# A change to a kernel

A Trainium2 kernel in raw Bass. Each change is traced through the code before it is run; then its result is given, and at the end why.

## The inputs

From the reference program:

~~~python
kernel_name = 'mk_audio_tower_d2_tok_audfeat512_r4_ba1c73'
~~~

The reference program's inputs, by name, type and shape:

~~~text
x: float32 [32, 750, 64]
L0_tok_W: float32 [1024, 128]
L0_tok_b: float32 [128]
L0_tok_gamma: float32 [128]
L0_tok_beta: float32 [128]
L0_attn_A_log: float32 [128, 16]
L0_attn_ln_gamma: float32 [128]
L0_attn_ln_beta: float32 [128]
L0_attn_delta_W: float32 [128, 1]
L0_attn_delta_b: float32 [1]
L0_attn_B_W: float32 [128, 2048]
L0_attn_B_b: float32 [2048]
L0_attn_C_W: float32 [128, 2048]
L0_attn_C_b: float32 [2048]
L0_attn_D_W: float32 [128, 128]
L0_attn_D_b: float32 [128]
L0_attn_D_scale: float32 [128]
L0_attn_key_W: float32 [128, 64]
L0_attn_key_b: float32 [64]
L0_attn_recall_W: float32 [64, 128]
L0_attn_recall_b: float32 [128]
L0_attn_gate_W: float32 [128, 1]
L0_attn_gate_b: float32 [1]
L0_attn_M: float32 [64, 64]
L0_ffn_w_gating: float32 [128, 6]
L0_ffn_gamma: float32 [128]
L0_ffn_w1: float32 [6, 128, 512]
L0_ffn_w2: float32 [6, 512, 128]
L1_attn_qkv_w: float32 [384, 128]
L1_attn_qkv_b: float32 [384]
L1_attn_rpb: float32 [16, 13]
L1_attn_proj_w: float32 [128, 128]
L1_attn_proj_b: float32 [128]
L1_ffn_router_w: float32 [11, 128]
L1_ffn_W1: float32 [6, 128, 341]
L1_ffn_b1: float32 [6, 341]
L1_ffn_W2: float32 [6, 341, 128]
L1_ffn_b2: float32 [6, 128]
~~~

## The kernel

This version passes the check below. Parts that the changes do not touch are left out, as marked.

~~~python
import math
from contextlib import ExitStack
import concourse.bass as bass
from concourse import mybir
def audio_tower(nc, t, out):
    f32 = mybir.dt.float32
    f32r = mybir.dt.float32r
    ALU = mybir.AluOpType
    ACT = mybir.ActivationFunctionType
    AX = mybir.AxisListType.X
    B, L, D = out.shape
    CB = 4
    NCH = B // CB
    NP = NCH // 2
    CT = CB * L
    TOK = B * L
    G = L + 1
    NS = 16
    NE = 6
# ... lines 20 to 26 left out
    K = 7
    HEADS = 16
    OH = K * HEADS
    NPART = 11
    LG0 = 400
    TS = 128
    NTILE = (TOK + NE * (TS - 1)) // TS
    NTILE += NTILE % 2
    NTHR = -(-TOK // TS)
# ... lines 36 to 43 stand in the diff
    NH = NCH // HB
    names = [("tok_b", 1), ("ln_gamma", 1), ("ln_beta", 1), ("D_b", 1), ("D_scale", 1),
             ("recall_b", 1), ("ffn_gamma", 1), ("qkv_b", 3), ("A_log", NS), ("B_b", NS),
             ("C_b", NS), ("b1", 2 * NE), ("delta_b", 1), ("gate_b", 1), ("rpb_mid", 1)]
    at, NCOL = {}, 0
# ... lines 49 to 52 left out
    with ctx:
        def sb(name, shape, dt=f32):
            return ctx.enter_context(nc.sbuf_tensor("s_" + name, shape, dt))
        def sem(name):
            return ctx.enter_context(nc.semaphore(name))
# ... lines 58 to 69 left out
        qb = unused[:, 1:2]
# ... lines 71 to 92 left out
        psum = ctx.enter_context(nc.psum_tensor("psum", [128, 8, 512], f32))
        XD = D + 4
        RX = TOK + TS
        EMPTY = NE // 2 * RX
        XROWS = EMPTY + (NTILE - TOK // TS) * TS
# ... lines 98 to 102 left out
        def take(*shape, parts=128):
# ... lines 104 to 108 left out
            assert taken[0] <= R_COLS
# ... lines 110 to 114 left out
        def bank(b, parts=128, n=CT):
            return psum[0:parts, b, 0:n]
        def bank_tm(b):
            return psum[0:L, b, 0:CB * D].rearrange("p (j d) -> p j d", j=CB)
# ... lines 119 to 131 left out
        class Tally:
# ... lines 133 to 140 left out
            def loop(self, trips, per):
                start = self.base + self.n
                with self.eng.Fori(0, trips) as i:
# ... lines 144 to 154 left out
        def col(name, k=0):
            return cols[:, at[name] + k:at[name] + k + 1]
        class Norm:
            def __init__(self, tag, n, second=False):
                self.n = n
                self.var_ready = sem(tag + "_var_ready")
                self.rstd_ready = sem(tag + "_rstd_ready")
# ... lines 162 to 166 left out
        def norm_stats(dve, nm, step, src, u, two=False):
# ... lines 168 to 182 left out
            ins.then_inc(nm.var_ready, 1)
        def norm_pool(pool, nm, step, u, c, ready, two):
            if two:
                wait_apart(pool, nm.xs1_ready, c + 1)
                last = pool.tensor_tensor(rs2[:, u], pa2[:, u], mhalf2[:, :, :], ALU.pow)
            else:
                step.add(pool.tensor_scalar(pa[:, u, :], mv[:, u, :, 1], 1.0, EPS, ALU.mult, ALU.add))
                step.wait()
                last = pool.tensor_tensor(rstd[:, u, :], pa[:, u, :], mhalf, ALU.pow)
            last.then_inc(ready, 1)
        def norm_apply(dve, nm, u, c, two=False):
            dve.wait_ge(nm.xT_ready, nm.n * (c + 1))
            if two:
                dve.wait_ge(nm.xs1_ready, c + 1)
            for j in range(CB):
                ins = dve.tensor_scalar(xs[:, u, j, :], H[:, bass.ds(c * CB + j, 1), :].rearrange("p a d -> p (a d)"),
                                        mv[:, u, j, 0:1], rstd[:, u, j:j + 1], ALU.subtract, ALU.mult)
            ins.then_inc(nm.xs_ready, 1)
# ... lines 201 to 210 left out
        def norm_transposes(pe, nm, u, c, banks):
            for w in range(nm.n):
                if w:
                    pe.wait_ge(nm.xs1_ready, c + 3)
                else:
                    pe.wait_ge(nm.xs_ready, c + 1)
                pe.wait_ge(nm.xT_free, nm.n * c + w + 1)
                b = banks[w if nm.n == 2 else u]
                for j in range(CB):
                    ins = pe.transpose(psum[:, b, j * L:(j + 1) * L], (xs1 if w else xs)[:, u, j, :], ident[0:L, 0:L])
                ins.then_inc(nm.xT_ready, 1)
        def norm_copies(act, nm, u, c, banks, scale=None, bias=None, dst=xfm, hi=None):
            for w in range(nm.n):
                wait_apart(act, nm.xT_ready, 2 * nm.n + nm.n * c + w + 1)
                b = banks[w if nm.n == 2 else u]
                if w == 0:
                    if nm.n == 1 and hi is not None:
                        ins = act.activation(fm(hi, u), bank(b), ACT.Copy)
                    else:
                        ins = act.activation(dst[:, u] if dst is lgx else fm(dst, c), bank(b), ACT.Copy)
                else:
                    act.activation(fm(hi, c), bank(b), ACT.Identity, scale=scale, bias=bias)
                    ins = act.activation(fm(xnfm, c), bank(b), ACT.Identity, scale=scale, bias=bias)
                ins.then_inc(nm.xT_free, 1)
# ... lines 235 to 314 left out
        before = take(L, parts=L)
# ... lines 316 to 320 left out
        tile_no = take(NTILE, parts=1)
        tile_at = take(NTILE, NE, parts=1)
        tile_rest = take(NTILE, parts=1)
# ... lines 324 to 332 left out
        t_cmp = take(NTILE, 2 * NE + 1, parts=1)
        t_oh = take(NTILE, 2 * NE, parts=1)
        t_from = take(NTILE, 2 * NE, parts=1)
        t_exp = take(NTILE, parts=1)
        t_off = take(NTILE, parts=1)
        tile_x = take(NTILE, parts=1).bitcast(mybir.dt.int32)
        tile_e = sb("tile_e", [1, NTILE], mybir.dt.int32)
# ... lines 340 to 342 left out
        NSL = 4
        assert NTILE % NSL == 0
        w1 = take(NSL, HID)
# ... lines 346 to 348 left out
        xeT = take(2, TS)
        ot_at = taken[0]
        ot = take(NSL, D)
        ids = take(NTILE).bitcast(mybir.dt.uint32)
        w1_ready = [sem("w1_ready%d" % s) for s in range(NSL)]
# ... lines 354 to 356 left out
        xt_ready = [sem("xt_ready0"), sem("xt_ready1")]
        xT_mm = sem("xT_mm")
# ... lines 359 to 363 left out
        ot_stored = [sem("ot_stored%d" % s) for s in range(NSL)]
# ... lines 365 to 367 left out
        hid = take(2, HT, TS)
        assert taken[0] <= 6 * CT
# ... lines 370 to 372 left out
        W_COLS = 3 * D + D + K * 2 * HEADS + K * D + OH + CT + 2 * NT1 * D + NR + NR * NE + NE + NE * NPART + NE * CB + D
# ... lines 374 to 377 left out
        sel = take(K, 2 * HEADS)
        spread = take(K, D, parts=OH)
        rpb_w = take(OH, parts=K)
        posc = take(CT, parts=K)
# ... lines 382 to 389 left out
        assert d_end <= W_AT and taken[0] == W_AT + W_COLS
        taken[0] = d_end
        qkv = take(2, 3, CT)
        assert taken[0] <= W_AT
        taken[0] = hid_end
        prod = take(K, CT)
        S_fm = take(CT, parts=OH)
        P_tm = take(2, CB, OH, parts=L)
        P_hi, P_lo = (x[0:OH, 2 * CT:4 * CT].rearrange("p (u t) -> p u t", u=2) for x in (xn_hi, xn_lo))
        spread_r = xn_hi[0:OH, 4 * CT:4 * CT + K * D].rearrange("p (o d) -> p o d", o=K)
        spread_ready, P_hi_ready = sem("spread_ready"), sem("P_hi_ready")
        pv = take(2, CT)
        pv_t = take(2, CT)
        mx = take(2, CB, HEADS, parts=L)
        sm = take(2, CB, HEADS, parts=L)
        nE = Norm("e", 1)
        wE_ready, qb_ready = sem("wE_ready"), sem("qb_ready")
        qkv_mm, qkv_ready = sem("qkv_mm"), sem("qkv_ready")
        prod_r, S_mm, S_ready = sem("at_prod"), sem("S_mm"), sem("S_ready")
# ... lines 409 to 413 left out
        fr = take(NR, CT)
        wr = take(NR, CB)
        wrt = take(NR, CB, NE)
        facc = take(CT)
        ftmp = take(3, CT)
        def product_slot(c, o):
            if o == 0:
                return pv[:, c % 2]
            return xnfm[:, o * CT:(o + 1) * CT] if c == 0 else pv_t[:, o % 2]
        def qkv_banks(c):
            return ((4, 0, 5), (0, 1, 4))[c] if c < 2 else (6, 7, 3)
        fo = take(2, CB, D, parts=L)
        srep = take(CB)
        z = take(8, 16, parts=CB)
        zs = take(8, parts=CB)
        euler = take(1, parts=CB)
        bias_added = sem("bias_added")
        nmean = take(2, CB, parts=L)
        nmr = take(2, CB, parts=L)
# ... lines 433 to 436 left out
        assert taken[0] <= W_AT
        assert taken[0] <= ot_at
# ... lines 439 to 471 left out
        def _(sp):
# ... lines 473 to 487 left out
            with sp.Fori(1, NP) as i:
# ... lines 489 to 500 left out
            with sp.Fori(2, NPAIR) as i:
# ... lines 502 to 509 left out
            for dst, name in ((w_qkv, "w_qkv"), (w_proj, "w_proj"), (sel, "sel"), (spread, "spread"),
                              (rpb_w, "rpb_w"), (posc, "posc")):
# ... lines 512 to 517 left out
            w_at = [sp.alloc_register("w_at%d" % s) for s in range(NSL)]
            def load_rows(t_, u):
                sp.reg_load(x_at[u], tile_x[0:1, bass.ds(t_, 1)])
                rows_from(t_, u)
            def rows_from(t_, u):
                sp.wait_ge(id_ready, t_ + 1)
                sp.dma_start(xt[:, u], x_sorted[bass.ds(sp.snap(x_at[u], min_val=0, max_val=XROWS - TS), TS)])\
                    .then_inc(xt_ready[u], 16)
            def load_w1(t_, s, first=False):
                sp.reg_load(w_at[s], tile_e[0:1, bass.ds(t_, 1)])
                if not first:
                    sp.wait_ge(h_mm, t_ - 1)
# ... lines 530 to 546 left out
            with sp.Fori(NFULL // NSL - 1, NTILE // NSL - 2) as i:
                for s in range(NSL):
                    load_rows(i * NSL + 2 + s, s % 2)
                    load_w1(i * NSL + 4 + s, s)
            def load_expert_rows(c):
                sp.dma_start(seqs(OG, c), y_rows[c * CT:(c + 1) * CT].rearrange("(b l) d -> l b d", l=L))\
                    .then_inc(og_ready[c % 2], 16)
            for s in range(NSL):
                load_rows(NTILE - NSL - 2 + s, s % 2)
                load_w1(NTILE - NSL + s, s)
            for u in range(2):
                load_rows(NTILE - 2 + u, u)
            for s in range(NSL):
                sp.wait_ge(ot_stored[s], 16 * (NTILE // NSL))
# ... lines 561 to 566 left out
            with sp.Fori(0, NP - 1) as i:
# ... lines 568 to 579 left out
        def _(pool):
# ... lines 581 to 595 left out
            def rstd_stream(c):
                pool.wait_ge(nA.var_ready, c + 1)
                norm_pool(pool, nA, step, c % 2, c, nA.rstd_ready, True)
# ... lines 599 to 613 left out
            def add_state(n, u, first=False):
                wait_apart(pool, prod_ready, n + 3)
                if not first:
# ... lines 617 to 621 left out
            with pool.Fori(0, NPAIR - 2) as i:
                for u in range(2):
                    add_state(i * 2 + 2 + u, u)
            def rstd_c(c):
                pool.wait_ge(nC.var_ready, c + 1)
                norm_pool(pool, nC, step, c % 2, c, nC.rstd_ready, True)
            def scatter(i, lo, hi):
                for b in range(i * BP + lo, i * BP + hi):
# ... lines 630 to 640 left out
            for i in range(NP):
                pool.wait_ge(nC.xs1_ready, 2 + 2 * i + 2)
                pool.wait_ge(slot_ready, i + 1)
                if i < NP - 1:
                    scatter(i, 0, 1)
                    rstd_c(2 * i + 3)
                    scatter(i, 1, BP)
                    if i < NP - 2:
# ... lines 649 to 662 stand in the diff
                g = f * NU + e
                if e == 1:
                    unit_out(pool, f, 0)
                    if f:
                        pool.wait_ge(fT_ready, f)
# ... lines 668 to 672 left out
            def rstd_e(c):
                u = 1 - c % 2
                pool.wait_ge(nE.var_ready, c + 1)
                step.add(pool.tensor_scalar(pa[:, u, :], mv[:, u, :, 1], 1.0, EPS, ALU.mult, ALU.add))
                step.add(pool.tensor_scalar(nmean[:, u, :], mv[:, u, :, 0], -1.0, 0.0, ALU.mult, ALU.add))
                step.wait()
                step.add(pool.tensor_tensor(rstd[:, u, :], pa[:, u, :], mhalf, ALU.pow))
                step.wait()
                pool.tensor_tensor(nmr[:, u, :], nmean[:, u, :], rstd[:, u, :], ALU.mult).then_inc(nE.rstd_ready, 1)
            def rstd_f(c):
                u = c % 2
                pool.wait_ge(nF.var_ready, c + 1)
# ... lines 685 to 689 left out
                pool.tensor_tensor(nmr[:, u, :], nmean[:, u, :], rstd[:, u, :], ALU.mult).then_inc(nF.rstd_ready, 1)
            def projection_bias(c):
                pool.wait_ge(nE.xs_ready, c + 1)
# ... lines 693 to 697 left out
            def weighted_sum(c, after_second):
                for o in range(1, K):
                    pool.wait_ge(pb_free, c * K + o + 1)
                    if o > 1:
                        pool.wait_ge(pv_add, c * (K - 1) + o - 1)
# ... lines 703 to 715 stand in the diff
                add_expert(c - 2, 1)
                if 1 <= c <= NCH:
                    rstd_f(c - 1)
                add_expert(c - 2, 2)
                add_expert(c - 2, 3)
# ... lines 721 to 728 left out
        def _(act):
# ... lines 730 to 733 left out
            act.activation(A_pos[:, :], cols[:, at["A_log"]:at["A_log"] + NS], ACT.Exp).then_inc(prep_act, 1)
            act.sem_inc(y_fm_ready, 2)
            act.sem_inc(nA.xT_free, 2)
            def load_table(func, k):
                act.activation(unused[:, k:k + 1], ident[:, 0:1], func)
            def bias_copy(c):
# ... lines 740 to 742 left out
                act.activation(y_fm[:, u], bank(u), ACT.Identity, bias=col("tok_b"), scale=1.0)\
                    .then_inc(y_fm_ready, 1)
            def embed_norm(c):
                u = c % 2
                act.wait_ge(nA0[1], c + 1)
                if c >= 2:
                    act.wait_ge(nA.var_ready, c - 1)
                for j in range(CB):
                    ins = act.activation(yn[:, u, j, :], bank_tm(2 + u)[:, j, :], ACT.Identity,
                                         scale=rstd0[:, u, j:j + 1], bias=nmr0[:, u, j:j + 1])
                ins.then_inc(yT_free, 1)
            def softplus(c):
                d = dl[:, 1 + c * CT:1 + c * CT + CT]
                act.wait_ge(delta_read, 2 + c + 1)
                act.activation(d, d, ACT.Exp).then_inc(delta_act, 1)
                act.wait_ge(delta_act, 2 * c + 1)
                act.activation(d, d, ACT.Ln, bias=1.0, scale=1.0).then_inc(delta_act, 1)
# ... lines 760 to 762 left out
            def first_minus(lo, hi):
                a, b = lo * CT, hi * CT
                act.wait_ge(delta_act, 2 * hi)
                return act.activation(ea[:, a:b], dl[:, 1 + a:1 + b], ACT.Exp, scale=A_neg[:, 0:1])
            def first_plus(lo, hi):
                a, b = lo * CT, hi * CT
                act.wait_ge(delta_act, 2 * hi)
                return act.activation(ra[:, 0, a:b], dl[:, a:b], ACT.Exp, scale=A_pos[:, 0:1])
            act.sem_inc(nA.xs1_ready, 2)
            bias_copy(0)
            for c in range(NCH + 2):
# ... lines 774 to 784 left out
                if c >= 2:
                    norm_copies(act, nA, c % 2, c - 2, (4, 5), col("ln_gamma"), col("ln_beta"), hi=xn_hi)
# ... lines 787 to 795 left out
            load_table(ACT.Tanh, 0)
            def tanh(n, u):
                wait_apart(act, th_free, n + 1)
                act.activation(th[:, u], dl[:, 1:1 + TOK], ACT.Tanh, scale=A_half[:, bass.ds(n, 1)])\
                    .then_inc(th_ready, 1)
            def exp_minus(n):
                wait_apart(act, ea_free, n + 1)
                act.activation(ea, dl[:, 1:1 + TOK], ACT.Exp, scale=A_neg[:, bass.ds(n, 1)])\
                    .then_inc(ea_ready, 1)
            def exp_plus(n, u):
                wait_apart(act, ra_free, n + 1)
                act.activation(ra[:, u], dl[:, 0:TOK], ACT.Exp, scale=A_pos[:, bass.ds(n, 1)])\
# ... lines 808 to 815 left out
            def group(tile, u, h):
                return tile[:, u, h * HB * CT:(h + 1) * HB * CT].rearrange("p (s n) -> p s n", s=HB)
            def mean_of(n, u):
                wait_apart(act, bc_free, NH + (n * 2 + 1) * NH)
                act.activation(part[:, u], part[:, u], ACT.Identity, scale=1.0 / TOK,
                               accum_out=mean[:, u:u + 1]).then_inc(mean_ready, 1)
            def silus(i, us=(0, 1), first=False):
                for u in us:
                    n = i * 2 + u
                    act.wait_ge(prod_ready, n + 1)
                    for h in range(NH):
                        wait_apart(act, bc_mm, n * 2 * NH + h + 1)
                        act.activation(group(bufB, u, h), psum[:, h * HB:(h + 1) * HB, 0:CT], ACT.Silu,
                                       bias=cols[:, bass.ds(n + at["B_b"], 1)], scale=1.0,
                                       accum_out=part[:, u, h:h + 1]).then_inc(bc_free, 1)
                    if not first:
                        act.wait_ge(Y_added, 16 * n - 16)
                    for h in range(NH):
                        wait_apart(act, bc_mm, n * 2 * NH + NH + h + 1)
                        act.activation(group(bufC, u, h), psum[:, h * HB:(h + 1) * HB, 0:CT], ACT.Silu,
                                       bias=cols[:, bass.ds(n + at["C_b"], 1)], scale=1.0).then_inc(bc_free, 1)
# ... lines 837 to 847 left out
            with act.Fori(0, NPAIR // 2 - 1) as i:
# ... lines 849 to 854 left out
            load_table(ACT.Sigmoid, 0)
            for h in range(NH):
                act.wait_ge(skip_mm, h + 1)
                act.activation(Y[:, h * HB * CT:(h + 1) * HB * CT].rearrange("p (s n) -> p s n", s=HB),
                               psum[:, h * HB:(h + 1) * HB, 0:CT], ACT.Identity, bias=skip_b[:, 0:1], scale=1.0)\
                    .then_inc(y_summed, 1)
            act.sem_inc(nC.xT_free, 2)
            def gate_of(c):
                act.wait_ge(hm_mm, c + 1)
                act.wait_ge(hm_free, c + 1)
                act.activation(sig[:, c % 2], bank(2 + c % 2), ACT.Sigmoid, bias=col("gate_b"), scale=1.0)\
                    .then_inc(sig_ready, 1)
            def logits_in(c):
                act.wait_ge(lg_mm, c + 1)
                norm_copies(act, nC, c % 2, c, (6, 7), dst=lgx)
# ... lines 870 to 883 left out
            act.activation(ex, lg, ACT.Exp).then_inc(rt_b, 1)
            load_table(ACT.Gelu, 0)
            act.mul(qb, col("qkv_b"), SCALE).then_inc(qb_ready, 1)
            act.wait_ge(qb_ready, 1)
            act.sem_inc(nE.xT_free, 2)
            act.sem_inc(hid_ready, 2)
            act.sem_inc(ot_ready, 2)
            def gelu(t, u):
                act.wait_ge(o_mm, t + 1)
                act.wait_ge(h_mm, t + 3)
                act.activation(hid[:, u].rearrange("p j t -> p (j t)"), psum[:, 2 + u, 0:HID], ACT.Gelu)\
                    .then_inc(hid_ready, 1)
            def rows_out(t, s, stored=None):
                if stored is not None:
# ... lines 898 to 903 stand in the diff
                        act.wait_ge(ot_stored[r], 16 * len(range(r, N_HEAD, NSL)))
                act.dma_start(seqs(OG, c), y_rows[c * CT:(c + 1) * CT].rearrange("(b l) d -> l b d", l=L))\
                    .then_inc(og_ready[c % 2], 16)
            def spread_hi(r):
# ... lines 908 to 918 left out
            for s in range(NSL):
# ... lines 920 to 922 left out
            head = N_HEAD // NSL
            with act.Fori(1, head) as i:
                for s in range(NSL):
                    rows_out(i * NSL + s, s, i * 16)
                    gelu(i * NSL + s + 2, s % 2)
            for t_ in range(head * NSL, NTILE - NSL):
                rows_out(t_, t_ % NSL, t_ // NSL * 16)
                if t_ == N_HEAD + 1:
# ... lines 931 to 936 stand in the diff
            last = NTILE - NSL
            def normed_e(c):
                u = 1 - c % 2
                act.wait_ge(nE.rstd_ready, c + 1)
                act.wait_ge(nE.xT_ready, c + 1)
                for j in range(CB):
                    ins = act.activation(xs[:, u, j, :], H[:, c * CB + j, :], ACT.Identity,
                                         scale=rstd[:, u, j:j + 1], bias=nmr[:, u, j:j + 1])
                ins.then_inc(nE.xs_ready, 1)
            def rows_scaled(c):
# ... lines 947 to 949 left out
                for j in range(c * CB, (c + 1) * CB):
                    ins = act.activation(OG[:, j, :], OG[:, j, :], ACT.Copy, scale=gate[:, j:j + 1])
# ... lines 952 to 954 left out
            def gelus(f, lo, hi):
                if not 0 <= f < NCH:
                    return
                for layer, e, j in FFN[lo:hi]:
                    if layer == 1:
# ... lines 960 to 972 left out
                        act.activation(fr[:, j] if e == NE else fh[:, e % 4, j], bank(i % 2), ACT.Gelu,
                                       bias=b1r[:, j:j + 1] if e == NE else col("b1", 2 * e + j), scale=1.0)\
                            .then_inc(f_free, 1)
            def rest_out(f):
# ... lines 977 to 981 left out
                act.activation(ftmp[:, g % 3], bank((2, 4)[g % 2]), ACT.Copy).then_inc(fr_out, 1)
            def qkv_out(c):
                for k, b in enumerate(qkv_banks(c)):
                    act.wait_ge(qkv_mm, c * 3 + k + 1)
                    act.activation(qkv[:, c % 2, k], bank(b), ACT.Identity,
                                   bias=qb if k == 0 else col("qkv_b", k),
# ... lines 988 to 994 stand in the diff
                if 2 <= c and c + 1 < NCH:
                    normed_e(c + 1)
                act.wait_ge(sub_done, c + 1)
                act.activation(P_tm[:, c % 2], P_tm[:, c % 2], ACT.Exp).then_inc(exp_done, 1)
            def normed_f(c):
                u = c % 2
                act.wait_ge(nF.rstd_ready, c + 1)
                act.wait_ge(nF.xT_ready, c + 1)
                for j in range(CB):
                    ins = act.activation(xs[:, u, j, :], H[:, c * CB + j, :], ACT.Identity,
                                         scale=rstd[:, u, j:j + 1], bias=nmr[:, u, j:j + 1])
                ins.then_inc(nF.xs_ready, 1)
            def shares_out(c):
# ... lines 1008 to 1023 stand in the diff
            qkv_out(1)
            rows_scaled(2)
            for c in range(1, NCH + 2):
                if 2 <= c < NCH:
                    qkv_out(c)
# ... lines 1029 to 1031 left out
                if c < NCH:
                    rows_scaled(c + 2)
                    scores_out(c)
                    exponential(c)
                if c <= NCH:
                    normed_f(c - 1)
                    norm_copies(act, nF, (c - 1) % 2, c - 1, (5, 5), hi=xn_hi)
                if c < NCH:
                    shares_out(c)
                    load_table(ACT.Gelu, 0)
# ... lines 1042 to 1049 left out
                if c + 1 < NCH:
                    norm_copies(act, nE, c % 2, c + 1, (7, 7))
# ... lines 1052 to 1054 left out
        def _(dve):
# ... lines 1056 to 1059 left out
            step.add(dve.tensor_tensor(skip_b[:, 0:1], col("D_b"), col("D_scale"), ALU.mult))
# ... lines 1061 to 1093 left out
            def stream_moments(c):
# ... lines 1095 to 1105 left out
                dve.tensor_tensor(pa2[:, u, 1, :], pa2[:, u, 1, :], inv2[:, :], ALU.mult).then_inc(nA.var_ready, 1)
            def stream_norm(c):
                dve.wait_ge(nA.rstd_ready, c + 1)
                norm_apply(dve, nA, c % 2, c, True)
# ... lines 1110 to 1114 left out
            def delta_arg(c):
                dve.wait_ge(delta_mm, c + 1)
                dve.tensor_scalar(dl[:, c * CT + 1:c * CT + 1 + CT], bank(6 + c % 2), col("delta_b"), DELTA_CAP,
                                  ALU.add, ALU.min).then_inc(delta_read, 1)
            def memory_weight():
                dve.wait_ge(prep_mm, 1)
                dve.tensor_copy(MR[:, :], psum[0:64, 7, 0:D]).then_inc(prep_cp, 1)
            def memory_bias():
                dve.wait_ge(prep_mm, 2)
                step.add(dve.tensor_copy(w_mem[:, :], psum[:, 7, 0:D]))
                dve.tensor_tensor(mem_b[:, :], psum[:, 7, D:D + 1], col("recall_b"), ALU.add).then_inc(prep_read, 1)
# ... lines 1126 to 1257 left out
            def normed(c):
                dve.wait_ge(nC.rstd_ready, c + 1)
# ... lines 1260 to 1287 left out
            def place(i):
# ... lines 1289 to 1296 left out
                dve.tensor_tensor(rank, cum8, by_expert(psum[0:L, 0, LG0:LG0 + NE]), ALU.add).then_inc(cnt_read, 1)
# ... lines 1298 to 1305 left out
            def tile_list(lo, hi, k):
                n = hi - lo
                first = start[:, k, :]
# ... lines 1309 to 1321 left out
                for a in range(2):
                    step.add(dve.scalar_tensor_tensor(at_[:, :, a * NE:(a + 1) * NE], per_tile(shift[:, a], NE), -float(TS),
                                                      tile_at[:, lo:hi, :], ALU.mult, ALU.add))
                step.wait()
                dve.scalar_tensor_tensor(tile_e[:, lo:hi], c[:, :, NE:NE + 1].rearrange("p t o -> p (t o)"), -float(NE),
                                         t_exp[:, lo:hi], ALU.mult, ALU.add).then_inc(tile_ready, 1)
                tt(oh, oh, at_, ALU.mult)
                step.add(dve.tensor_reduce(t_off[:, lo:hi], oh, AX, ALU.add))
                step.wait()
                dve.tensor_tensor(tile_x[:, lo:hi], t_off[:, lo:hi], tile_rest[:, lo:hi], ALU.add)\
                    .then_inc(tile_ready, 1)
            def full_tiles():
                dve.wait_ge(seen_mm, 1)
                step.add(dve.scalar_tensor_tensor(over, per_thr(psum[0:1, 2, 0:NE]), -float(TS - 1), thr,
# ... lines 1336 to 1342 left out
                tile_list(0, NFULL, 0)
                step.add(dve.tensor_scalar(listed, start[:, 0, :], float(NFULL), None, ALU.min))
# ... lines 1345 to 1348 left out
            def other_tiles():
                dve.wait_ge(cnt_mm, NP + 1)
                dve.tensor_tensor(over, per_thr(psum[0:1, 0, LG0:LG0 + NE]), thr, ALU.is_gt).then_inc(cnt_read, 1)
# ... lines 1352 to 1357 left out
                tile_list(NFULL, NTILE, 1)
# ... lines 1359 to 1381 left out
            step.add(dve.memset(start[:, 1, 0:1], float(NFULL)))
# ... lines 1383 to 1406 left out
            def tile_in(t, u):
                dve.wait_ge(xT_mm, t + 3)
                dve.tensor_copy(ids[:, bass.ds(t, 1)], xt[:, u, D:D + 1]).then_inc(id_ready, 1)
                dve.wait_ge(h_mm, t + 1)
                dve.tensor_scalar(xeT[:, u], psum[:, u, 0:TS], col("ffn_gamma"), None, ALU.mult).then_inc(xeT_ready, 1)
            tile_in(0, 0)
            tile_in(1, 1)
            gate_shares()
            tile_in(2, 0)
            gate_ratio()
            tile_in(3, 1)
            gate_scale()
            def first_layer_lo(r):
                o = slice(r * NT1 // 4, (r + 1) * NT1 // 4)
                dve.wait_ge(v1_hi_ready, r + 1)
                dve.tensor_tensor(v1_lo[:, o], v1[:, o], v1_hi[:, o].bitcast(f32), ALU.subtract).then_inc(v1_split, 1)
# ... lines 1423 to 1429 stand in the diff
                dve.wait_ge(og_ready[c], 16)
                for j in range(c * CB, (c + 1) * CB):
                    step.add(dve.scalar_tensor_tensor(H[:, j, :], OG[:, j, :], gate[:, j:j + 1], H[:, j, :],
                                                      ALU.mult, ALU.add))
                step.wait()
            def expert_stats(c):
                norm_stats(dve, nE, step, seqs(H, c), 1 - c % 2)
            def first_experts(c):
                dve.wait_ge(og_scaled, c - 1)
# ... lines 1439 to 1455 stand in the diff
            def per_head(x):
                return x.rearrange("p j (h o) -> p j h o", o=1).to_broadcast([L, CB, HEADS, K])
            def both_ends(x3, first, apart, step_l):
                x = x3[:, :, first:first + E0]
                return bass.AP(x.tensor, x.offset, list(x.ap[:-1]) + [[apart, 2], [step_l, E0]])
            def windowed(u, o, other, k, op_out):
                q3 = other.rearrange("p (j l) -> p j l", j=CB)
                k3 = qkv[:, u, k].rearrange("p (j l) -> p j l", j=CB)
                o3 = op_out.rearrange("p (j l) -> p j l", j=CB)
                yield o3[:, :, E0:E1], q3[:, :, E0:E1], k3[:, :, o:o + E1 - E0]
                yield both_ends(o3, 0, E1, 1), both_ends(q3, 0, E1, 1), both_ends(k3, o, L - K, 0)
# ... lines 1467 to 1483 left out
            def weigh_expert(f, e):
# ... lines 1485 to 1491 left out
                dve.scalar_tensor_tensor(ftmp[:, g % 3].rearrange("p (j l) -> p j l", j=CB),
                                         bank((2, 4)[g % 2]).rearrange("p (j l) -> p j l", j=CB),
# ... lines 1494 to 1508 left out
            def store_last():
                g = NCH - 1
                dve.wait_ge(out_done[g % 2], 16 * (g // 2 + 1))
                for j in range(CB):
# ... lines 1513 to 1529 stand in the diff
                dve.wait_ge(proj_mm, c + 1)
                dve.wait_ge(bias_added, c + 1)
                step.add(dve.tensor_tensor(seqs(H, c), bank_tm(6), seqs(H, c), ALU.add))
                step.wait()
                norm_stats(dve, nF, step, seqs(H, c), c % 2)
            def scores_less_max(c):
                u = c % 2
                s4 = psum[0:L, 5, 0:CB * OH].rearrange("p (j o h) -> p j h o", j=CB, o=K)
# ... lines 1538 to 1551 left out
            def split_stream(c):
                dve.wait_ge(nF.xT_free, c + 3)
                dve.tensor_tensor(fm(xn_lo, c % 2), bank(5), fm(xn_hi, c % 2).bitcast(f32), ALU.subtract)\
                    .then_inc(xf_split, 1)
            def stream_sums(c):
                dve.tensor_reduce(srep, bank(5).rearrange("p (b l) -> p b l", b=CB), AX, ALU.add)\
                    .then_inc(srep_ready, 1)
            def shares_rest(c):
                dve.wait_ge(P_hi_ready, c + 1)
                dve.tensor_tensor(P_lo[:, c % 2], bank(3, OH), P_hi[:, c % 2].bitcast(f32), ALU.subtract)\
                    .then_inc(P_fm_ready, 1)
            def router_largest(f):
                dve.wait_ge(lgt_mm, f + 1)
                sums = psum[0:CB, 5, 448:448 + NPART]
# ... lines 1566 to 1589 left out
            def expert_weights(f):
                dve.wait_ge(ew_mm, f + 1)
                step.add(dve.tensor_copy(ew, psum[:, 5, 464:464 + NE * CB].rearrange("p (e b) -> p e b", e=NE)))
# ... lines 1593 to 1598 left out
                dve.wait_ge(ew_ready, f + 1)
            def offset(c, o):
                dve.wait_ge(pb_mm, c * K + o + 1)
                if c and o >= 3:
                    dve.wait_ge(pv_add, c * (K - 1) + o - 2)
# ... lines 1604 to 1610 stand in the diff
            for o in range(K):
                offset(0, o)
            first_experts(2)
            score_products(1)
            for c in range(1, NCH + 2):
# ... lines 1616 to 1626 left out
                if 2 <= c < NCH:
                    score_products(c)
# ... lines 1629 to 1665 left out
        def _(pe):
# ... lines 1667 to 1670 left out
            def embed(c, lo, hi):
                u = c % 2
                if lo == 0:
# ... lines 1674 to 1677 left out
                for n in range(lo, hi):
# ... lines 1679 to 1681 left out
                    ins = pe.matmul(bank(u).rearrange("p (b l) -> p b l", b=CB), w_emb[:, j, h, :],
# ... lines 1683 to 1692 left out
            def delta(c):
                pe.wait_ge(nA.xT_free, 2 + 2 * c + 2)
                pe.wait_ge(delta_read, c + 1)
                pe.matmul(bank(6 + c % 2), wprep[:, 1, :], fm(xnfm, c), start=True, stop=True).then_inc(delta_mm, 1)
            def to_fm(nm, i, banks):
                for u in range(2):
                    norm_transposes(pe, nm, u, i * 2 + u, banks)
            def keep_busy_1(n):
                for _ in range(n):
                    pe.matmul(bank(1), wprep[:, 1, :], fm(xnfm, 0), start=True, stop=True)
# ... lines 1703 to 1706 left out
            for c in range(NCH + 3):
# ... lines 1708 to 1713 left out
                if c == 2:
                    pe.wait_ge(prep_cp, 1)
                    pe.matmul(psum[:, 7, 0:D], wprep[0:64, 3, :], MR[:, :], start=True, stop=True)
                    pe.matmul(psum[:, 7, D:D + 1], MR[:, :], keyb[:, :], start=True, stop=True).then_inc(prep_mm, 1)
# ... lines 1718 to 1773 left out
            def read_memory(c):
# ... lines 1775 to 1782 left out
                pe.matmul(bank(2 + u), wprep[:, 2, :], fm(Y, c), start=True, stop=True).then_inc(hm_mm, 1)
# ... lines 1784 to 1848 left out
            def tile_in(t, u):
                pe.wait_ge(xt_ready[u], 8 * (t - u) + 16)
                pe.transpose(psum[:, u, 0:TS], xt[:, u, 0:D], ident[:, :]).then_inc(xT_mm, 1)
            e_new = [pe.alloc_register("e_new0"), pe.alloc_register("e_new1")]
# ... lines 1853 to 1857 left out
            def expert(reg):
                return pe.snap(reg, min_val=0, max_val=NE - 1)
            def layer1(t, s):
                u = s % 2
                pe.wait_ge(w1_ready[s], (t - s) * 4 + 16)
                pe.wait_ge(xeT_ready, t + 1)
                pe.wait_ge(hid_ready, t + 1)
                for j in range(HT):
                    ins = pe.matmul(psum[:, 2 + u, j * TS:(j + 1) * TS], w1[:, s, j * D:(j + 1) * D], xeT[:, u],
                                    start=True, stop=True)
                ins.then_inc(h_mm, 1)
            def layer2(t, u, e):
                pe.wait_ge(hid_ready, t + 3)
                pe.wait_ge(ot_ready, t + 1)
                for j in range(HT):
                    ins = pe.matmul(psum[:, 6 + u, 0:D], hid[:, u, j], w2[:, bass.ds(e, 1), j].rearrange("p a d -> p (a d)"),
                                    start=(j == 0), stop=(j == HT - 1))
                ins.then_inc(o_mm, 1)
# ... lines 1876 to 1878 left out
            def moe_step(t, s, more=True):
                u = s % 2
                layer1(t, s)
                if more:
                    next_expert(t + 1, 1 - u)
                    tile_in(t + 1, 1 - u)
                layer2(t - 1, 1 - u, expert(e_old[1 - u] if more else e_new[1 - u]))
            pe.wait_ge(cnt_read, NP + 1)
            tile_in(0, 0)
            next_expert(0, 0, False)
            next_expert(1, 1, False)
            layer1(0, 0)
            tile_in(1, 1)
            layer1(1, 1)
            next_expert(2, 0)
            tile_in(2, 0)
            pe.wait_ge(w2_ready, 16)
            layer2(0, 0, expert(e_old[0]))
            moe_step(2, 2)
            moe_step(3, 3)
            pe.wait_ge(tile_ready, 4)
            with pe.Fori(1, NTILE // NSL - 1) as i:
                for s in range(NSL):
                    moe_step(i * NSL + s, s)
            def keep_busy(n, cols=CT):
                for _ in range(n):
                    pe.matmul(bank(2)[:, 0:cols], w_proj, w_qkv.rearrange("p k d -> p (k d)")[:, 0:cols],
                              start=True, stop=True)
            pe.sem_inc(nF.xT_ready, 2)
            def ffn(f, lo, hi):
                if not 0 <= f < NCH:
                    return
                for layer, e, j in FFN[lo:hi]:
                    n = FT * e + j
                    if layer == 1:
# ... lines 1914 to 1917 left out
                        o = bank(i % 2)
# ... lines 1919 to 1921 left out
                    else:
# ... lines 1923 to 1931 left out
                        ins = pe.matmul(bank((2, 4)[g % 2]), v2[:, n], fr[:, j] if e == NE else fh[:, e % 4, j],
# ... lines 1933 to 1935 left out
            def result_tm(g):
# ... lines 1937 to 1939 left out
                if g + 3 < NCH:
                    pe.wait_ge(qkv_ready, (g + 3) * 3 + 2)
# ... lines 1942 to 1946 left out
            def result_last():
# ... lines 1948 to 1950 left out
                for j in range(CB):
                    pe.matmul(psum[0:L, LAST[j], 0:D], facc[:, j * L:(j + 1) * L], ident[:, :], start=True, stop=False)
                pe.wait_ge(fr_out, NCH)
                for j in range(CB):
                    pe.matmul(psum[0:L, LAST[j], 0:D], ftmp[:, (NCH * NU - 1) % 3, j * L:(j + 1) * L], ident[:, :],
                              start=False, stop=True).then_inc(fT_ready, 1)
            def qkv_of(c):
                pe.wait_ge(nE.xT_free, c + 3)
                if c > 1:
                    pe.wait_ge(pb_free, c * K)
                for k, b in enumerate(qkv_banks(c)):
                    pe.matmul(bank(b), w_qkv[:, k, :], fm(xfm, c), start=True, stop=True).then_inc(qkv_mm, 1)
            def project(c):
                if c and c + 1 < NCH:
                    pe.wait_ge(qkv_ready, (c + 1) * 3 + 1)
                else:
                    pe.wait_ge(pb_free, (c + 1) * K)
                pe.wait_ge(pv_add, (c + 1) * (K - 1))
# ... lines 1969 to 1991 stand in the diff
                pe.wait_ge(S_ready, c + 1)
                for j in range(CB):
                    ins = pe.transpose(psum[0:L, 5, j * OH:(j + 1) * OH], S_fm[:, j * L:(j + 1) * L], ident[0:OH, 0:OH])
                ins.then_inc(ST_ready, 1)
            def shares_fm(c):
                pe.wait_ge(P_ready, c + 1)
                for j in range(CB):
                    ins = pe.transpose(psum[0:OH, 3, j * L:(j + 1) * L], P_tm[:, c % 2, j], ident[0:L, 0:L])
                ins.then_inc(PT_ready, 1)
            def spread_out(c, o):
                if o == 0:
# ... lines 2003 to 2005 left out
                    if c:
                        pe.wait_ge(nF.var_ready, c)
# ... lines 2008 to 2012 left out
                pe.matmul(bank(6 + o % 2), spread_r[:, o, :], P_lo[:, c % 2], start=True, stop=False)
                pe.matmul(bank(6 + o % 2), spread_r[:, o, :], P_hi[:, c % 2], start=False, stop=True).then_inc(pb_mm, 1)
            def router_logits(f):
                pe.wait_ge(srep_ready, f + 1)
                pe.matmul(psum[0:CB, 5, 448:448 + NPART], srep, smallw[:, NE:NE + NPART], start=True, stop=True)\
                    .then_inc(lgt_mm, 1)
            def router_spread(f):
                pe.wait_ge(wc_ready, f + 1)
                pe.matmul(psum[:, 5, 464:464 + NE * CB], ones4, ewd.rearrange("p e b -> p (e b)"),
# ... lines 2022 to 2037 stand in the diff
            shares_fm(0)
            qkv_of(1)
            for o in range(K):
                spread_out(0, o)
                keep_busy(1, 2 * L)
            project(0)
            scores(1)
            for c in range(1, NCH + 2):
# ... lines 2046 to 2064 left out
                if tail:
                    norm_transposes(pe, nF, f % 2, f, (5, 5))
# ... lines 2067 to 2093 left out
                if c + 1 < NCH:
                    pe.wait_ge(pb_free, c * K + K - 1)
                    norm_transposes(pe, nE, c % 2, c + 1, (7, 7))
# ... lines 2097 to 2101 left out
def kernel(**inp):
# ... lines 2103 to 2106 left out
    B, S, C = a["x"].shape
    L = (S - 16) // 8 + 1
    G, D, CB, NS, NE, K, HEADS = L + 1, 128, 4, 16, 6, 7, 16
# ... lines 2110 to 2137 left out
    TOK = B * L
    NTILE = (TOK + NE * 127) // 128
# ... lines 2140 to 2174 left out
    sel = np.zeros((D, K, 2 * HEADS), f)
    spread = np.zeros((K * HEADS, K, D), f)
    rpb_w = np.zeros((K, K * HEADS), f)
# ... lines 2178 to 2186 left out
    first = np.clip(pos - K // 2, 0, L - K) - pos + K - 1
    away = (first[None] == np.arange(K)[:, None]).astype(f)
    away[K // 2] -= 1
    t["posc"] = c_(np.tile(away, (1, CB)))
# ... lines 2191 to 2221 left out
~~~

## The check

Each version is built for the chip and then run in the instruction-level simulator with its race detector on. The run must end, and the outputs must be finite and agree with the reference within bounds. A version can fail by a data race, a semaphore race, a deadlock, NaN or inf, wrong values, a read of memory that it has not written, or a refusal by the build. The simulator fills memory that was never written with NaN and refuses most reads of bytes that still belong to an earlier tile.

## Change 1, to the kernel above

~~~diff
--- before.py
+++ after.py
@@ -36,8 +36,8 @@
     N_SEEN = (B - 2 * CB) * L
     N_LOOSE = (NE * (TS - 1) - N_SEEN % TS) // TS * TS + N_SEEN % TS
     NFULL = (N_SEEN - N_LOOSE) // TS // 4 * 4
-    N_HEAD = NFULL + NE
-    assert NFULL >= (2 * CT + NE * (TS - 1)) // TS
+    NFULL = min(NFULL, 8)
+    N_HEAD = max(NFULL + NE, (2 * CT + NE * (TS - 1)) // TS)
     SCALE = float(D // HEADS) ** -0.5
     EPS = 1e-5
     HB = 2
@@ -649,14 +649,16 @@
                         rstd_c(2 * i + 4)
                 else:
                     scatter(i, 0, BP)
-            for n in range(NTILE):
-                if n == NTILE - 6:
-                    pool.wait_ge(nE.var_ready, 1)
-                    norm_pool(pool, nE, step, 1, 0, nE.rstd_ready, False)
+            def store_tile(n):
                 pool.wait_ge(id_ready, 2 + n + 1)
                 pool.wait_ge(ot_ready, n + 3)
                 pool.indirect_dma_start(y_rows, bass.IndirectOffsetOnAxis(ap=ids[:, n:n + 1], axis=0),
                                         ot[:, n % NSL], None).then_inc(ot_stored[n % NSL], 16)
+            for n in range(NTILE - 2):
+                if n == NTILE - 8:
+                    pool.wait_ge(nE.var_ready, 1)
+                    norm_pool(pool, nE, step, 1, 0, nE.rstd_ready, False)
+                store_tile(n)
             def add_expert(f, e):
                 if not 0 <= f < NCH:
                     return
@@ -703,13 +705,16 @@
                     pool.tensor_tensor(pv[:, c % 2], pv[:, c % 2], product_slot(c, o), ALU.add).then_inc(pv_add, 1)
                     if o == 2:
                         after_second()
+            rstd_e(1)
+            store_tile(NTILE - 2)
+            store_tile(NTILE - 1)
             step.add(pool.memset(euler, math.e))
             step.wait()
             for c in range(NCH + 2):
                 add_expert(c - 3, NE)
                 if 2 <= c <= NCH:
                     projection_bias(c - 1)
-                if c + 1 < NCH:
+                if c and c + 1 < NCH:
                     rstd_e(c + 1)
                 if c == 0:
                     projection_bias(0)
@@ -898,6 +903,13 @@
                     act.wait_ge(ot_stored[s], stored)
                 act.wait_ge(o_mm, t + 3)
                 act.activation(ot[:, s], psum[:, 6 + s % 2, 0:D], ACT.Copy).then_inc(ot_ready, 1)
+            def first_stream():
+                norm_copies(act, nE, 1, 0, (5, 5))
+            def first_heads():
+                for k, b in enumerate(qkv_banks(0)):
+                    act.wait_ge(qkv_mm, k + 1)
+                    act.activation(qkv[:, 0, k], bank(b), ACT.Identity, bias=qb if k == 0 else col("qkv_b", k),
+                                   scale=SCALE if k == 0 else 1.0).then_inc(qkv_ready, 1)
             def first_rows(c):
                 if c == 0:
                     for r in range(NSL):
@@ -931,6 +943,10 @@
                     first_rows(0)
                 if t_ == N_HEAD + 3:
                     first_rows(1)
+                if t_ == NTILE - 6:
+                    first_stream()
+                if t_ == NTILE - 5:
+                    first_heads()
                 gelu(t_ + 2, t_ % 2)
                 if t_ in (N_HEAD - 2, N_HEAD - 1):
                     spread_hi(t_ - N_HEAD + 2)
@@ -988,7 +1004,7 @@
                                    scale=SCALE if k == 0 else 1.0).then_inc(qkv_ready, 1)
             def scores_out(c):
                 act.wait_ge(S_mm, 4 * (c + 1))
-                act.activation(S_fm, bank(3, OH), ACT.Identity, bias=col("rpb_mid")[0:OH], scale=1.0).then_inc(S_ready, 1)
+                act.activation(S_fm, bank(3 if c else 4, OH), ACT.Identity, bias=col("rpb_mid")[0:OH], scale=1.0).then_inc(S_ready, 1)
             def exponential(c):
                 if c > 1:
                     load_table(ACT.Exp, 0)
@@ -1008,16 +1024,14 @@
                 act.wait_ge(PT_ready, c + 1)
                 act.activation(P_hi[:, c % 2], bank(3, OH), ACT.Copy).then_inc(P_hi_ready, 1)
             rows_out(last, 0, 4 * last)
-            norm_copies(act, nE, 1, 0, (5, 5))
             gelu(last + 2, 0)
             rows_out(last + 1, 1, 4 * last)
-            qkv_out(0)
+            scores_out(0)
             gelu(last + 3, 1)
+            load_table(ACT.Exp, 0)
             rows_out(last + 2, 2, 4 * last)
+            exponential(0)
             rows_out(last + 3, 3, 4 * last)
-            load_table(ACT.Exp, 0)
-            scores_out(0)
-            exponential(0)
             normed_e(1)
             norm_copies(act, nE, 0, 1, (7, 7))
             shares_out(0)
@@ -1423,7 +1437,7 @@
             for r in range(4):
                 tile_in(4 + r, r % 2)
                 first_layer_lo(r)
-            with dve.Fori(4, NTILE // 2 - 2) as i:
+            with dve.Fori(4, NTILE // 2 - 4) as i:
                 for u in range(2):
                     tile_in(i * 2 + u, u)
             def early_rows(c):
@@ -1439,17 +1453,6 @@
                 step.add(dve.tensor_tensor(seqs(H, c), seqs(OG, c), seqs(H, c), ALU.add))
                 step.wait()
                 expert_stats(c)
-            t0 = NTILE - NSL
-            early_rows(0)
-            tile_in(t0, 0)
-            expert_stats(0)
-            tile_in(t0 + 1, 1)
-            dve.wait_ge(nE.rstd_ready, 1)
-            norm_apply(dve, nE, 1, 0)
-            tile_in(t0 + 2, 0)
-            early_rows(1)
-            tile_in(t0 + 3, 1)
-            expert_stats(1)
             for u in range(2):
                 dve.sem_inc(out_done[u], 16)
             E0, E1 = K // 2, L - K // 2
@@ -1513,17 +1516,18 @@
                     dve.wait_ge(fT_ready, g + j + 1)
                     dve.tensor_tensor(fo[:, g % 2, j, :], psum[0:L, LAST[j], 0:D], H[:, g * CB + j, :], ALU.add)\
                         .then_inc(out_ready, 1)
-            def score_products(c):
-                dve.wait_ge(qkv_ready, c * 3 + 2)
+            def score_products(c, first=0, last=K):
+                if first == 0:
+                    dve.wait_ge(qkv_ready, c * 3 + 2)
                 q3, k3 = (qkv[:, c % 2, k].rearrange("p (j l) -> p j l", j=CB) for k in (0, 1))
                 p4 = prod.rearrange("p o (j l) -> p o j l", j=CB)
-                for lo, w0 in ((0, 0), (E1, L - K)):
+                for lo, w0 in ((0, 0), (E1, L - K)) if first == 0 else ():
                     dve.tensor_tensor(
                         p4[:, :, :, lo:lo + E0],
                         q3[:, :, lo:lo + E0].rearrange("p (o j) l -> p o j l", o=1).to_broadcast([D, K, CB, E0]),
                         k3[:, :, w0:w0 + K].rearrange("p j (o l) -> p o j l", l=1).to_broadcast([D, K, CB, E0]),
                         ALU.mult)
-                for o in range(K):
+                for o in range(first, last):
                     dve.tensor_tensor(p4[:, o, :, E0:E1], q3[:, :, E0:E1], k3[:, :, o:o + E1 - E0], ALU.mult)\
                         .then_inc(prod_r, 1)
             def residual_stats(c):
@@ -1604,7 +1608,23 @@
                 for dst, a, b in windowed(c % 2, o, bank(6 + o % 2), 2, product_slot(c, o)):
                     ins = dve.tensor_tensor(dst, a, b, ALU.mult)
                 ins.then_inc(pb_free, 1)
-            score_products(0)
+            t0 = NTILE - 8
+            tile_in(t0, 0)
+            tile_in(t0 + 1, 1)
+            early_rows(0)
+            tile_in(t0 + 2, 0)
+            expert_stats(0)
+            tile_in(t0 + 3, 1)
+            dve.wait_ge(nE.rstd_ready, 1)
+            norm_apply(dve, nE, 1, 0)
+            tile_in(t0 + 4, 0)
+            tile_in(t0 + 5, 1)
+            early_rows(1)
+            expert_stats(1)
+            score_products(0, 0, 2)
+            tile_in(t0 + 6, 0)
+            score_products(0, 2)
+            tile_in(t0 + 7, 1)
             scores_less_max(0)
             shares(0)
             shares_rest(0)
@@ -1969,23 +1989,24 @@
                 for j in range(CB):
                     ins = pe.matmul(bank_tm(6)[:, j, :], pv[:, c % 2, j * L:(j + 1) * L], w_proj, start=True, stop=True)
                 ins.then_inc(proj_mm, 1)
-            def quarter(q):
-                return psum[32 * q:min(32 * q + 32, OH), 3, 0:CT]
+            def quarter(q, b):
+                return psum[32 * q:min(32 * q + 32, OH), b, 0:CT]
             def edges(x):
                 return bass.AP(x.tensor, x.offset, [list(x.ap[0]), [L, CB], [L - K // 2, 2], [1, K // 2]])
             def scores(c):
                 pe.wait_ge(qkv_ready, c * 3 + 3)
+                bk = 3 if c else 4
                 for o in range(K):
                     q = o % 4
                     m = min(32, OH - 32 * q)
                     pe.wait_ge(prod_r, c * K + o + 1)
-                    ins = pe.matmul(quarter(q), sel[:, o, 0:m], prod[:, o], start=(o < 4), stop=(o >= 4))
+                    ins = pe.matmul(quarter(q, bk), sel[:, o, 0:m], prod[:, o], start=(o < 4), stop=(o >= 4))
                     if o >= 4:
                         ins.then_inc(S_mm, 1)
                     if o == 3:
                         for q in range(4):
                             m = min(32, OH - 32 * q)
-                            ins = pe.matmul(edges(quarter(q)), rpb_w[:, 32 * q:32 * q + m], edges(posc),
+                            ins = pe.matmul(edges(quarter(q, bk)), rpb_w[:, 32 * q:32 * q + m], edges(posc),
                                             start=False, stop=(q + 4 >= K))
                         ins.then_inc(S_mm, 1)
             def scores_tm(c):
@@ -2022,16 +2043,17 @@
                           start=True, stop=True).then_inc(ew_mm, 1)
             t0 = NTILE - NSL
             pe.sem_inc(nE.xT_ready, 2)
+            norm_transposes(pe, nE, 1, 0, (5, 5))
             moe_step(t0, 0)
-            moe_step(t0 + 1, 1)
-            norm_transposes(pe, nE, 1, 0, (5, 5))
-            moe_step(t0 + 2, 2)
             pe.wait_ge(wE_ready, 6 * 16)
             qkv_of(0)
-            moe_step(t0 + 3, 3, False)
-            layer2(NTILE - 1, 1, expert(e_new[1]))
+            moe_step(t0 + 1, 1)
+            moe_step(t0 + 2, 2)
             scores(0)
+            layer1(t0 + 3, 3)
             scores_tm(0)
+            layer2(t0 + 2, 0, expert(e_new[0]))
+            layer2(t0 + 3, 1, expert(e_new[1]))
             keep_busy(6)
             pe.wait_ge(ot_ready, NTILE + 2)
             norm_transposes(pe, nE, 0, 1, (7, 7))
~~~

### Trace

1. The hunks, in order.
 - Constants: `NFULL` is capped at 8, and `N_HEAD` becomes a max.
 - Pool: `store_tile` is split out, the nE rstd moves to n == NTILE-8, and the last two stores follow `rstd_e(1)`.
 - ACT: `first_stream` (bank 5) and `first_heads` (banks 4, 0, 5) move into the tile loop at t_ = NTILE-6 and NTILE-5. `scores_out(0)` reads bank 4. The tail is reordered.
 - DVE: the tile loop stops two trips earlier. The early rows, stats, norm and score products are interleaved with the last eight `tile_in`. `score_products` gains a range.
 - PE: `quarter` takes a bank (4 for c = 0). `norm_transposes(nE)` moves before `moe_step(t0, 0)`, `qkv_of(0)` moves after it, and `scores(0)` precedes `layer1(t0 + 3, 3)`.

2. Constants. `psum[:, h*HB:(h+1)*HB]` for h < NH limits NCH to 8, so B is at most 32. With B = 32, L = 120 as a trial: TOK = 3840 and NTILE = 4602 // 128 = 35, then 36, which meets `assert NTILE % NSL == 0`. The old NFULL is 16 against a need of 13. Now NFULL = 8 and N_HEAD = max(14, 13) = 14. `first_rows` falls at t_ = 15 and 17, before NTILE-8 = 28. The list builder is partly left out, so whether 14 tiles cover the first two chunks cannot be settled in full. The max repeats the bound of the removed assert.

3. Pool and early DVE order: can they deadlock? The rstd at n = 28 follows stores 0 to 27 and waits `nE.var_ready` 1. DVE gives that at `expert_stats(0)`, after `tile_in(t0 + 2, 0)`, tile 30. `early_rows(0)` needs `og_ready[0]`, issued by ACT at t_ = 15, which needs layer 2 of tile 15 only. `norm_apply` waits `nE.xT_ready` 1, supplied by `pe.sem_inc(nE.xT_ready, 2)` after the PE loop. That loop's last layer 1 is tile 31, and DVE's `tile_in(t0 + 3, 1)` supplies it just before `norm_apply`. No cycle arises.

4. DVE counts. The loop runs tiles 8 to 2*(18-4)-1 = 27, then 28 to 35 are explicit, so each tile occurs once. `score_products(0, 0, 2)` emits the edges and o = 0, 1, and `score_products(0, 2)` emits o = 2 to 6, so `prod_r` gets seven increments.

5. `first_stream`. PE transposes into bank 5 before `moe_step(t0, 0)`. ACT copies at t_ = NTILE-6 = 30 and raises `nE.xT_free` to 3. `qkv_of(0)` waits `pe.wait_ge(nE.xT_free, c + 3)` = 3 before it overwrites bank 5. Bank 5 is ordered.

6. `qkv_of(0)` writes `qkv_banks(0)` = (4, 0, 5). Bank 0 is also the target of PE's `tile_in(t, 0)`: `psum[:, u, 0:TS]`. Is bank 0 free when q/k/v are written? The last tile there is t0 = 32. `layer1(32)` in `moe_step(t0, 0)` waits `xeT_ready` 33, raised when DVE has read that bank. That direction closes.

7. Is bank 0 still held when the next tile comes? The PE queue after `qkv_of(0)` is `moe_step(t0 + 1, 1)`, t = 33, u = 1: `layer1(33, 1)`, `next_expert(34, 0)`, `tile_in(34, 0)`, `layer2(32, 0, ...)`. The call `tile_in(34, 0)` transposes into bank 0, columns 0 to 127. The k projection occupies bank 0, columns 0 to CT-1, until ACT's `first_heads` copies it with k = 1. An ordering would need PE to wait on `qkv_ready` 2 or on an ACT increment issued after that copy.

8. The waits in between are as follows.
 - `layer1(33)`: `hid_ready` 34. The counter starts at 2 and `gelu(n)` makes it n + 3, so this is gelu(31), which ACT issues at t_ = 29, two trips before `first_heads` at t_ = 31.
 - `xeT_ready` 34: DVE `tile_in(33)`, issued as `tile_in(t0 + 5, 1)` before `score_products(0, 0, 2)`, the first DVE wait on `qkv_ready`.
 - `w1_ready[1]`: SP's weight load, gated by `h_mm` only.
 - `tile_in(34, 0)`: `pe.wait_ge(xt_ready[u], 8 * (t - u) + 16)`. SP's load of tile 34 waits `id_ready` 35, which (starting at 2) means the ids of tile 32, copied by DVE `tile_in(t0 + 4, 0)`. No `qkv_ready` stands behind it.
 - `next_expert` is left out. Its printed role is to set the expert registers, and no printed line puts an ACT wait there.
 The first PE wait that follows `first_heads` is a later one: `hid_ready` for gelu(33), issued after `first_heads` at t_ = 31. `layer2(33)` needs it, and that comes after the transpose.

9. Timing of the conflict. ACT waits `qkv_mm` 1 and copies bank 4, then waits `qkv_mm` 2 and copies bank 0, while PE goes on through the third projection, layer 1 and the transpose. The Trainium skill's PSUM page says that the hardware does not arbitrate: TensorE writing a bank while ScalarE reads the same bank and quadrant is a collision. Beyond that, the transpose can overwrite the first 128 columns of k before the copy. PE order gives no help, because ACT is another engine. In the old code all `tile_in` calls had been issued when `qkv_of(0)` ran after `moe_step(t0 + 2, 2)`, so bank 0 had no later tile. The move removes that protection.

10. Remaining places. Scores in bank 4: `scores(0)` waits `qkv_ready` 3, so q has left bank 4, and bank 3 stays with tile 35's layer 1. `scores_tm(0)` writes bank 5 after `S_ready` 1, later than the v copy. `shares_fm(0)` uses bank 3 after `P_ready`. On ACT, `scores_out(0)`, `gelu(last + 3)` and `exponential(0)` are queued after gelu(34). `layer1(35)` after `scores(0)` needs gelu(33), which is already ahead of them. No hang appears here.

11. Forecast. The early pieces are mostly ordered, and bank 4 for the first scores is sound. The fault met first is in bank 0: the `tile_in(NTILE - 2, 0)` transpose against ACT's copy of k, with no printed wait between them. The race detector should report it whichever finishes first. Wrong k values would be only a consequence.

Verdict before the run: it fails with a data race (chance of passing: 10 in 100).

### Result

The version failed with a data race.

~~~text
PsumBankConflict: PSUM bank conflict (core 0): Activation READ(psum) and the earlier PE WRITE(psum) both use PSUM bank 0, partitions 0-31, and nothing orders them: the earlier instruction is PE instruction #1365 and engine Activation is only synchronized with PE instructions through #1359.
Prior Instruction I-6861 :  PE Matmult wait:S[xt_ready0]>=224 out=[dt.float32@psum_set:[[4096, 128], [1, 128]]] in=[dt.float32@s_ident_set:[[128, 128], [1, 128]], dt.float32@s_R_set+14821:[[29441, 128], [1, 128]]] start_tensor_calc=True stop_tensor_calc=True is_transpose=True tile_size=(128, 128) tile_position=(0, 0)  update:S[xT_mm]++1
Current Instruction I-2374 : ACT Activation wait:S[qkv_mm]>=2 out=[dt.float32@s_R_set+16249:[[29441, 128], [1, 368]]] in=[dt.float32@psum_set:[[4096, 128], [1, 368]], dt.float32@s_cols_set+8:[[73, 128], [1, 1]], 1, 0] func=ActivationFunctionType.Identity  update:S[qkv_ready]++1
~~~

## Trying a fix

Steps 7 to 9 found it. The message's PE transpose waits `xt_ready0` 224 = 8 * 26 + 16, so t = 26 = NTILE - 2. It is unordered with the Activation that waits `qkv_mm` 2, the copy of k. PE must wait for `qkv_ready` 2 before that `tile_in`.

~~~diff
--- before.py
+++ after.py
@@ -2048,5 +2048,9 @@
             pe.wait_ge(wE_ready, 6 * 16)
             qkv_of(0)
-            moe_step(t0 + 1, 1)
+            layer1(t0 + 1, 1)
+            pe.wait_ge(qkv_ready, 2)
+            next_expert(t0 + 2, 0)
+            tile_in(t0 + 2, 0)
+            layer2(t0, 0, expert(e_old[0]))
             moe_step(t0 + 2, 2)
             scores(0)
~~~

`qkv_ready` reaches 2 only after ACT's copy of bank 0, so the transpose comes after it. ACT reaches `first_heads` with tile 23's layer 2 and tile 24's layer 1, both queued earlier on PE, and Pool's store of tile 19; none needs the delayed transpose. PE's calls keep their order. The open risk is storage: `prod` is now written before the last tiles are taken in, and the placement of `tile_x` is left out. Chance of passing: 72 in 100.

The patched version passed the check.

The run confirms that the wait closes the race and brings no deadlock; it was not run on a chip. `prod` written early did no harm in this check. The patch cures the fault: `qkv_ready` 2 is exactly the copy out of bank 0. It gives up the overlap of that copy with the next `tile_in`, and with `layer2(t0, 0, expert(e_old[0]))`, which does not touch bank 0 but now queues behind the wait.

## Why change 1 failed

A `qkv_mm` wait orders ACT after a projection; a later PE write comes after ACT's copy only when PE first waits for `qkv_ready` 2 or for another increment that itself stands behind that copy. Before the change none was needed for `tile_in`, as `moe_step(t0 + 2, 2)`, with the last `tile_in`, stood before `qkv_of(0)`.

A chip could be harmed: the transpose can replace k's first 128 columns, and the Trainium skill's PSUM page says that such a write and read at once raise `PSUM_COLLISION`, unarbitrated.

The trace in hindsight. The trace's forecast was right, and steps 7 to 9 decided it. The patched version supplies the first of the two orderings that step 7 names. That step's "would need" is too narrow, and so is the "must wait" of the try: a wait on another engine's increment issued behind that engine's own wait on `qkv_ready` 2 would also order the pair.

Step 3's "needs layer 2 of tile 15 only" is false: the `ot_stored` waits, `16 * len(range(r, N_HEAD, NSL))`, also require the stores of tiles 0 to 13. Step 8's "gated by `h_mm` only" is false: on the SP queue `load_rows` comes first and waits `id_ready`. Step 8's "first PE wait that follows `first_heads`" passes over an earlier wait behind the copy of k: `layer1` of tile NTILE - 2 waits `xeT_ready`, which DVE's `tile_in(t0 + 6, 0)` raises after `score_products(0, 0, 2)` and its wait on `qkv_ready` 2. That wait too comes after the transpose. None of these changes the finding.

Step 2's L = 120 was a trial. The message's 368 columns give L = 92, so with B = 32 NTILE is 28, not 36, and the trial's tile 34 is tile 26. Step 8 rested on the left-out `next_expert`; the message settles that nothing there ordered the pair.

To carry over. When PE work is moved ahead of a later PE step that writes the same PSUM bank, list every later write to that bank and find, for each, a PE wait before it that stands behind the reading engine's copy out of the bank, directly or through another engine's wait.
